# Rescheduling the statistics pipeline, moving all tap layout to GpSimd, and extending GpSimd's share of the early normalisation in a raw-semaphore GroupNorm and circular convolution kernel

A Trainium2 kernel in raw Bass, reviewed for correctness before it was run.

## The reference

~~~python
import numpy as np
import jax
import jax.numpy as jnp
def _softmax(x, axis=-1):
    return jax.nn.softmax(x, axis=axis)
def _gelu(x):
    return jax.nn.gelu(x, approximate=True)
def _silu(x):
    return jax.nn.silu(x)
def _sigmoid(x):
    return jax.nn.sigmoid(x)
def _layernorm(x, axis=-1, eps=1e-5):
    m = jnp.mean(x, axis=axis, keepdims=True)
    v = jnp.var(x, axis=axis, keepdims=True)
    return (x - m) / jnp.sqrt(v + eps)
def _scatter_add(tgt, idx, src, axis=0):
    return tgt.at[idx].add(src)
def _segment_sum(src, seg, n):
    return jax.ops.segment_sum(src, seg, n)
kernel_name = 'mk_conv_preact_d1_conv_nchw384_624409'
def setup_inputs(seed: int = 0):
    np.random.seed(seed)
    _w = jnp.asarray
    def _rec_inputs():
        import jax
        import jax.numpy as jnp
        _gk = jax.random.key(seed)
        x = -0.0001476 + 0.9999 * jax.random.normal(jax.random.fold_in(_gk, 1), (32, 384, 56, 56), jnp.float32)
        return x
    x = _rec_inputs()
    def _L0_conv_setup():
        import jax, jax.numpy as jnp
        import numpy as np
        B, C, H, W = (32, 384, 56, 56)
        key = jax.random.key(seed)
        k1, k2, k3 = jax.random.split(key, 3)
        x = jax.random.normal(k1, (B, C, H, W), dtype=jnp.float32)
        weight = jax.random.normal(k2, (C, 1, H, 1), dtype=jnp.float32) * 0.02
        bias = jax.random.normal(k3, (C,), dtype=jnp.float32)
        return {'x': x, 'weight': weight, 'bias': bias}
    _L0_conv_all = _L0_conv_setup()
    _L0_conv_in = {k: v for k, v in _L0_conv_all.items() if k in ('weight', 'bias', )}
    del _L0_conv_all
    return {
        "x": x,
        "L0_conv_weight": _L0_conv_in["weight"],
        "L0_conv_bias": _L0_conv_in["bias"],
    }
def reference(x, L0_conv_weight, L0_conv_bias):
    import jax
    import jax.numpy as jnp
    def _L0_conv_ref(x, weight, bias):
        import jax, jax.numpy as jnp
        import numpy as np
        B, C, H, W = (32, 384, 56, 56)
        x_cat = jnp.concatenate([x, x[:, :, :-1, :]], axis=2)
        out = jax.lax.conv_general_dilated(x_cat, weight, window_strides=(1, 1), padding='VALID', dimension_numbers=('NCHW', 'OIHW', 'NCHW'), feature_group_count=x.shape[1])
        return out + bias[None, :, None, None]
    def _gn(v, G=32, eps=1e-5):
        B_, C_, H_, W_ = v.shape
        g = v.reshape(B_, G, C_ // G, H_, W_)
        m = jnp.mean(g, axis=(2, 3, 4), keepdims=True)
        s = jnp.var(g, axis=(2, 3, 4), keepdims=True)
        return ((g - m) / jnp.sqrt(s + eps)).reshape(v.shape)
    def _ln_c(v, eps=1e-6):
        m = jnp.mean(v, axis=1, keepdims=True)
        s = jnp.var(v, axis=1, keepdims=True)
        return (v - m) / jnp.sqrt(s + eps)
    def _ln_t(v, eps=1e-5):
        m = jnp.mean(v, axis=-1, keepdims=True)
        s = jnp.var(v, axis=-1, keepdims=True)
        return (v - m) / jnp.sqrt(s + eps)
    def _to_tokens(v):
        B_, C_, H_, W_ = v.shape
        return v.reshape(B_, C_, H_ * W_).transpose(0, 2, 1)
    def _from_tokens(t, like):
        B_, C_, H_, W_ = like.shape
        return t.transpose(0, 2, 1).reshape(B_, C_, H_, W_)
    x = x + _L0_conv_ref(_gn(x), L0_conv_weight, L0_conv_bias)
    return x
_drawn_inputs = setup_inputs
def setup_inputs(seed=0):
    import zlib
    import numpy as np
    out = dict(_drawn_inputs(seed))
    spreads = {}
    factors = {}
    for name, (base, spread) in spreads.items():
        noise = np.random.default_rng([zlib.crc32(name.encode()), seed]).standard_normal(out[name].shape)
        drawn = base * np.exp(spread * noise) if base else spread * noise
        out[name] = jnp.asarray(drawn.astype(out[name].dtype))
    for name, factor in factors.items():
        out[name] = (out[name] * factor).astype(out[name].dtype)
    return out
~~~

## The kernel before

This version passed the check below.

~~~python
import itertools
from contextlib import ExitStack
import concourse.bass as bass
from concourse import mybir
ALU = mybir.AluOpType
ACT = mybir.ActivationFunctionType
AXIS = mybir.AxisListType
F32 = mybir.dt.float32
B, C, H, W = 32, 384, 56, 56
GROUPS = 32
CG = C // GROUPS
EPS = 1e-5
PAR = 2
P = 128
SIDE = P // PAR
QUARTER = SIDE // 2
LANES = ((4, 5, 6, 3), (0, 1, 2, 3))
SHARED = 3
SPARE_ROWS = ((3, QUARTER), (P - QUARTER + 3, P))
DATA = PAR * H
PIECES = ((0, P, 2, 0), (1, P, 4, 64), (35, 99, 4, 96))
WIDE = (3, P, 4)
WIDE_ROWS = 32
WIDE_SLOTS = (0, 1)
BP = 8
HALVES = 2
CH = CG // HALVES
ROW = CH * W
FREE = BP * ROW
N = BP * W
UNITS = GROUPS * B // (PAR * BP)
PER_GROUP = UNITS // GROUPS
COUNT = CG * H * W
SUBS = HALVES * BP * 2
BLOCK = SIDE * CG
TAPS = PAR * BLOCK
COPIES = 4
SPARED_TAPS = QUARTER * 3 // 4 * CG
FULL_TAPS = QUARTER * CG
HALF_TAPS = (SPARED_TAPS, FULL_TAPS)
SPARED_QUARTER = (0, 1)
XS = 6
NS = 2
RS = 4
BANKS = 6
KEEP = 4
LEAD_STATS = 3
LEAD_COEF = 2
LEAD_NORM = 1
LATE = 4
ACT_BATCHES = 5
POOL_HELPED = (0, 1)
DVE_HELPED = (UNITS - 2, UNITS - 1)
USUAL = {"sums": 0, "mean": 4, "negmean": 2, "deviations": 1, "variance": 6, "add_vars": 3, "root": 3, "newton": 2}
AT_START = ({"sums": 3, "mean": 8, "negmean": 5, "deviations": 4, "variance": 11, "add_vars": 5, "root": 5, "newton": 5},
            {"sums": 1, "mean": 5, "negmean": 3, "deviations": 2, "variance": 8, "add_vars": 4, "root": 4, "newton": 3})
DVE_CH = (0, 2, 4, 6, 8, 10)
ACT_CH = (1, 3, 5, 7, 9, 11)
def row_of(i):
    q, g, j = i // QUARTER, i % QUARTER // 4, i % 4
    return 8 * LANES[q][j] + g
def is_data(p):
    return not (p % 4 == 3 and any(a <= p < b for a, b in SPARE_ROWS))
def through(channels, u, c):
    return u * len(channels) + sum(k <= c for k in channels)
def place(step, u):
    return (AT_START[u] if u < len(AT_START) else USUAL)[step]
def build(nc, firsts, seconds, wide_firsts, wide_second, bias, out):
    with ExitStack() as ctx:
        def sb(name, shape):
            return ctx.enter_context(nc.sbuf_tensor(name, shape, F32))
        def psum(name, shape):
            return ctx.enter_context(nc.psum_tensor(name, shape, F32))
        def sem(name):
            return ctx.enter_context(nc.semaphore(name))
        xt_even = sb("xt_even", [P, XS // 2, HALVES, FREE + FULL_TAPS])
        xt_odd = sb("xt_odd", [P, XS // 2, HALVES, FREE])
        xn = sb("xn", [P, NS, HALVES, FREE])
        kept = sb("kept", [P, KEEP, N])
        runs = sb("runs", [P, 2, TAPS])
        bias_all = sb("bias_all", [P, C])
        neg_mean = sb("neg_mean", [P, P])
        avg = sb("avg", [P, P])
        avg_dev = sb("avg_dev", [P, P])
        eps = sb("eps", [P, 1])
        warm = sb("warm", [P, 1])
        three_halves = sb("three_halves", [P, BP])
        st = sb("st", [P, RS, HALVES, BP, 6])
        mpart = sb("mpart", [P, BP, 2])
        msum = sb("msum", [P, RS, BP])
        nmean = sb("nmean", [P, RS, BP])
        dev = sb("dev", [P, RS, SUBS])
        var = sb("var", [P, RS, BP])
        r0 = sb("r0", [P, RS, BP])
        hv = sb("hv", [P, BP])
        newt = sb("newt", [P, BP])
        rstd = sb("rstd", [P, RS, BP])
        shift = sb("shift", [P, RS, BP])
        conv = [psum(f"conv{p}", [P, 512]) for p in range(BANKS)]
        p_mean = psum("p_mean", [P, 512])
        p_var = psum("p_var", [P, 512])
        slot_zeroed = [sem(f"slot_zeroed{s}") for s in range(XS)]
        x_loaded = [[sem(f"x_loaded{s}_{h}") for h in range(HALVES)] for s in range(XS)]
        out_stored = [[sem(f"out_stored{s}_{h}") for h in range(HALVES)] for s in range(XS)]
        bias_loaded = sem("bias_loaded")
        consts_set = sem("consts_set")
        runs_zeroed = sem("runs_zeroed")
        taps_laid = sem("taps_laid")
        pool_link = sem("pool_link")
        stats_ready = sem("stats_ready")
        msum_ready = sem("msum_ready")
        mean_ready = sem("mean_ready")
        nmean_ready = sem("nmean_ready")
        dev_ready = sem("dev_ready")
        pvar_ready = sem("pvar_ready")
        var_ready = sem("var_ready")
        r0_ready = sem("r0_ready")
        coef_ready = sem("coef_ready")
        norm_ready = sem("norm_ready")
        pool_normed = sem("pool_normed")
        dve_normed = sem("dve_normed")
        conv_ready = sem("conv_ready")
        dve_taken = sem("dve_taken")
        act_evicted = sem("act_evicted")
        pool_added = sem("pool_added")
        def slot_of(u):
            tile = xt_odd if u % 2 else xt_even
            return tile[:, u % XS // 2, :, :]
        def x_of(u, part=slice(0, FREE)):
            return slot_of(u)[:, :, part]
        def channel_of(values, c):
            half = values[:, c // CH, :].rearrange("k (b c w) -> k b c w", b=BP, c=CH)
            return half[:, :, c % CH, :]
        def bias_of(u, c):
            k = u // PER_GROUP * CG + c
            return bias_all[:, k:k + 1]
        def kept_of(u, c):
            return kept[:, (through(ACT_CH, u, c) - 1) % KEEP, :].rearrange("k (b w) -> k b w", b=BP)
        def bank(c):
            return conv[c % BANKS][:, 0:N]
        def bank_bw(c):
            return bank(c).rearrange("k (b w) -> k b w", b=BP)
        def taps_source(g, par, h):
            side = slice(par * SIDE, (par + 1) * SIDE)
            return slot_of(g * PER_GROUP)[side, h, FREE:FREE + HALF_TAPS[h]].rearrange("k (t c) -> k t c", t=QUARTER // 4)
        def taps_place(g, par, h):
            side = slice(par * SIDE, (par + 1) * SIDE)
            at = par * BLOCK + SPARED_QUARTER[par ^ h] * FULL_TAPS
            places = runs[side, g % 2, at:at + FULL_TAPS].rearrange("k (t c) -> k t c", t=QUARTER // 4)
            return places[:, :, 0:HALF_TAPS[h] // (QUARTER // 4)]
        block = ctx.enter_context(nc.Block())
        @block.sync
        def _(sp):
            def load(n, h):
                if n >= UNITS:
                    return
                slot = n % XS
                if n >= XS:
                    sp.wait_ge(out_stored[slot][h], 16 * len(PIECES) * (n // XS))
                source, width = (seconds[n // 2, h], FREE) if n % 2 else (firsts[h][n // 2], FREE + HALF_TAPS[h])
                for a, b, step, row in PIECES[:2]:
                    sp.dma_start(slot_of(n)[a:b:step, h, 0:width], source[row:row + len(range(a, b, step))]
                                 ).then_inc(x_loaded[slot][h], 16)
                if n in WIDE_SLOTS:
                    a, b, step = WIDE
                    source = wide_second[h] if n % 2 else wide_firsts[h][:]
                    sp.dma_start(slot_of(n)[a:b:step, h, 0:width], source).then_inc(x_loaded[slot][h], 16)
                else:
                    a, b, step, row = PIECES[2]
                    sp.dma_start(slot_of(n)[a:b:step, h, 0:width], source[row:DATA]).then_inc(x_loaded[slot][h], 16)
            def store(u, h):
                last = (h + 1) * CH - 1
                sp.wait_ge(dve_taken, through(DVE_CH, u, last))
                sp.wait_ge(pool_added, through(ACT_CH, u, last))
                for a, b, step, row in PIECES:
                    sp.dma_start(out[u, row:row + len(range(a, b, step)), h, :], x_of(u)[a:b:step, h, :]
                                 ).then_inc(out_stored[u % XS][h], 16)
            for h in range(HALVES):
                load(0, h)
            for h in range(HALVES):
                load(1, h)
            sp.dma_start(bias_all[:], bias).then_inc(bias_loaded, 16)
            for n in range(2, XS):
                sp.wait_ge(slot_zeroed[n], 1)
                for h in range(HALVES):
                    load(n, h)
            for u in range(UNITS):
                for h in range(HALVES):
                    store(u, h)
                    if u >= 1:
                        load(u - 1 + XS, h)
            for s in range(XS):
                for h in range(HALVES):
                    sp.wait_ge(out_stored[s][h], 16 * len(PIECES) * len(range(s, UNITS, XS)))
        @block.gpsimd
        def _(pool):
            link = itertools.count(1)
            def chained(ins):
                ins.then_inc(pool_link, 1)
                pool.wait_ge(pool_link, next(link))
            part = 1.0 / (H * SUBS // BP)
            for m, value in ((neg_mean, -part), (avg, 1.0 / COUNT), (avg_dev, part)):
                chained(nc.gpsimd.memset(m[:], 0.0))
                for par in range(PAR):
                    side = slice(par * SIDE, (par + 1) * SIDE)
                    chained(nc.gpsimd.memset(m[side, side], value))
                for a, b in SPARE_ROWS:
                    chained(nc.gpsimd.memset(m[:, a:b:4], 0.0))
            nc.gpsimd.memset(three_halves[:], 1.5).then_inc(consts_set, 1)
            pool.wait_ge(consts_set, 2)
            nc.gpsimd.memset(slot_of(4), 0.0).then_inc(slot_zeroed[4], 1)
            nc.gpsimd.memset(slot_of(5), 0.0).then_inc(slot_zeroed[5], 1)
            def add_means(n):
                r = n % RS
                pool.wait_ge(stats_ready, n + 1)
                chained(nc.gpsimd.tensor_tensor(
                    mpart[:], st[:, r, 0, :, :].rearrange("k b (e f) -> k b e f", e=2)[:, :, :, 1],
                    st[:, r, 1, :, :].rearrange("k b (e f) -> k b e f", e=2)[:, :, :, 1], ALU.add))
                nc.gpsimd.tensor_tensor(msum[:, r, :], mpart[:, :, 0], mpart[:, :, 1], ALU.add
                                        ).then_inc(msum_ready, 1)
            def deviations(n):
                r = n % RS
                pool.wait_ge(nmean_ready, n + 1)
                d = dev[:, r, :].rearrange("k (h b e) -> k h b e", h=HALVES, b=BP)
                for h in range(HALVES):
                    means = st[:, r, h, :, :].rearrange("k b (e f) -> k b e f", e=2)[:, :, :, 1]
                    nm = nmean[:, r, :].rearrange("k (b o) -> k b o", o=1).broadcast_to([P, BP, 2])
                    ins = nc.gpsimd.tensor_tensor(d[:, h], means, nm, ALU.add)
                    ins.then_inc(pool_link, 1)
                    top = next(link)
                pool.wait_ge(pool_link, top)
                nc.gpsimd.tensor_tensor(dev[:, r, :], dev[:, r, :], dev[:, r, :], ALU.mult).then_inc(dev_ready, 1)
            def newton(n):
                r = n % RS
                pool.wait_ge(var_ready, n + 1)
                chained(nc.gpsimd.tensor_scalar(hv[:], var[:, r, :], EPS, -0.5, ALU.add, ALU.mult))
                pool.wait_ge(r0_ready, n + 1)
                chained(nc.gpsimd.tensor_tensor(newt[:], r0[:, r, :], r0[:, r, :], ALU.mult))
                chained(nc.gpsimd.tensor_tensor(newt[:], newt[:], hv[:], ALU.mult))
                chained(nc.gpsimd.tensor_tensor(newt[:], newt[:], three_halves[:], ALU.add))
                chained(nc.gpsimd.tensor_tensor(rstd[:, r, :], newt[:], r0[:, r, :], ALU.mult))
                nc.gpsimd.tensor_tensor(shift[:, r, :], nmean[:, r, :], rstd[:, r, :], ALU.mult
                                        ).then_inc(coef_ready, 1)
            def lay_out(g, h):
                u = g * PER_GROUP
                pool.wait_ge(x_loaded[u % XS][h], 16 * len(PIECES) * (u // XS + 1))
                nc.gpsimd.tensor_copy(taps_place(g, 0, h), taps_source(g, 0, h)).then_inc(taps_laid, 1)
            def normalize(n, b):
                pool.wait_ge(coef_ready, n + 1)
                part = slice(b * ROW, (b + 1) * ROW)
                nc.gpsimd.tensor_scalar(xn[:, n % NS, :, part], x_of(n, part), rstd[:, n % RS, b:b + 1],
                                        shift[:, n % RS, b:b + 1], ALU.mult, ALU.add).then_inc(pool_normed, 1)
            def add_x(u, c):
                pool.wait_ge(act_evicted, through(ACT_CH, u, c))
                cell = channel_of(x_of(u), c)
                nc.gpsimd.tensor_tensor(cell, cell, kept_of(u, c), ALU.add).then_inc(pool_added, 1)
            for n in range(LEAD_COEF):
                add_means(n)
                deviations(n)
                if n == 0:
                    pool.wait_ge(runs_zeroed, 1)
                    for h in range(HALVES):
                        lay_out(0, h)
                newton(n)
                if n == 0:
                    for b in range(ACT_BATCHES, BP):
                        normalize(0, b)
            for u in range(UNITS):
                n = u + LEAD_COEF
                for k, c in enumerate(ACT_CH):
                    add_x(u, c)
                    if k in (1, 2) and u % PER_GROUP == PER_GROUP - 1 and u + 1 < UNITS:
                        lay_out((u + 1) // PER_GROUP, k - 1)
                    if u == 0 and ACT_BATCHES + k < BP:
                        normalize(1, ACT_BATCHES + k)
                    if n < UNITS:
                        if k == place("sums", u):
                            add_means(n)
                        if k == place("deviations", u):
                            deviations(n)
                        if k == place("newton", u):
                            newton(n)
        @block.vector
        def _(dve):
            nc.vector.memset(eps[:], EPS).then_inc(consts_set, 1)
            nc.vector.memset(runs[:], 0.0).then_inc(runs_zeroed, 1)
            def stats(first, last):
                for at in range(first, min(last, UNITS * HALVES * BP)):
                    n, h, b = at // (HALVES * BP), at // BP % HALVES, at % BP
                    if b == 0:
                        dve.wait_ge(x_loaded[n % XS][h], 16 * len(PIECES) * (n // XS + 1))
                    ins = nc.vector.bn_stats(st[:, n % RS, h, b, :], x_of(n)[:, h, b * ROW:(b + 1) * ROW])
                    if h == HALVES - 1 and b == BP - 1:
                        ins.then_inc(stats_ready, 1)
            def normalize(n, b0, b1):
                dve.wait_ge(coef_ready, n + 1)
                dve.wait_ge(conv_ready, (n - NS + 1) * CG)
                for b in range(b0, b1):
                    part = slice(b * ROW, (b + 1) * ROW)
                    nc.vector.tensor_scalar(xn[:, n % NS, :, part], x_of(n, part), rstd[:, n % RS, b:b + 1],
                                            shift[:, n % RS, b:b + 1], ALU.mult, ALU.add).then_inc(dve_normed, 1)
            def add_vars(n):
                dve.wait_ge(pvar_ready, n + 1)
                parts = p_var[:, n % RS * SUBS:(n % RS + 1) * SUBS]
                nc.vector.tensor_reduce(var[:, n % RS, :], parts.rearrange("k (h b e) -> k b h e", h=HALVES, b=BP),
                                        AXIS.XY, ALU.add).then_inc(var_ready, 1)
            def take(u, c):
                dve.wait_ge(conv_ready, u * CG + c + 1)
                cell = channel_of(x_of(u), c)
                nc.vector.scalar_tensor_tensor(out=cell, in0=bank_bw(c), scalar=bias_of(u, c), in1=cell,
                                               op0=ALU.add, op1=ALU.add).then_inc(dve_taken, 1)
            ALL = HALVES * BP
            stats(0, ALL * 3 // 2)
            add_vars(0)
            stats(ALL * 3 // 2, ALL * 2)
            stats(ALL * 2, ALL * 2 + 6)
            add_vars(1)
            dve.wait_ge(bias_loaded, 16)
            ends = (0, 3, 6, 8, 11, 13, 16)
            at_start = ((38, 41, 44, 47, 50, 53, 56), (56, 60, 64, 68, 72, 74, 76))
            for u in range(UNITS):
                begin = (u + LEAD_STATS) * ALL - LATE
                parts = at_start[u] if u < len(at_start) else [begin + e for e in ends]
                for k, c in enumerate(DVE_CH):
                    if u < UNITS - LEAD_STATS:
                        stats(parts[k], parts[k + 1])
                    take(u, c)
                    if u + LEAD_COEF < UNITS and k == place("add_vars", u):
                        add_vars(u + LEAD_COEF)
                    if u + LEAD_NORM in DVE_HELPED and k == 0:
                        normalize(u + LEAD_NORM, ACT_BATCHES, BP)
                if u == UNITS - 1 - LEAD_STATS:
                    stats(begin + ALL, UNITS * ALL)
        @block.scalar
        def _(act):
            def negmean(n):
                act.wait_ge(mean_ready, n + 1)
                nc.scalar.copy(nmean[:, n % RS, :], p_mean[:, n % RS * BP:(n % RS + 1) * BP]
                               ).then_inc(nmean_ready, 1)
            def root(n):
                act.wait_ge(var_ready, n + 1)
                nc.scalar.activation(r0[:, n % RS, :], var[:, n % RS, :], ACT.Abs_reciprocal_sqrt, bias=eps[:, 0:1]
                                     ).then_inc(r0_ready, 1)
            def batches(n):
                return ACT_BATCHES if n in POOL_HELPED + DVE_HELPED else BP
            def normalize(n, b0, b1):
                if n >= UNITS or b0 >= batches(n):
                    return
                if b0 == 0:
                    act.wait_ge(coef_ready, n + 1)
                    if n >= NS:
                        act.wait_ge(conv_ready, (n - NS + 1) * CG)
                for b in range(b0, b1):
                    part = slice(b * ROW, (b + 1) * ROW)
                    ins = nc.scalar.activation(xn[:, n % NS, :, part], x_of(n, part), ACT.Identity,
                                               scale=rstd[:, n % RS, b:b + 1], bias=shift[:, n % RS, b:b + 1])
                if b1 == batches(n):
                    ins.then_inc(norm_ready, 1)
            def lay_out(g):
                u = g * PER_GROUP
                for h in range(HALVES):
                    act.wait_ge(x_loaded[u % XS][h], 16 * len(PIECES) * (u // XS + 1))
                    nc.scalar.copy(taps_place(g, 1, h), taps_source(g, 1, h)).then_inc(taps_laid, 1)
            def evict(u, c):
                act.wait_ge(conv_ready, u * CG + c + 1)
                if through(ACT_CH, u, c) > KEEP:
                    act.wait_ge(pool_added, through(ACT_CH, u, c) - KEEP)
                nc.scalar.activation(kept_of(u, c), bank_bw(c), ACT.Identity, bias=bias_of(u, c)
                                     ).then_inc(act_evicted, 1)
            for n in (2, 3):
                nc.scalar.memzero(slot_of(n)).then_inc(slot_zeroed[n], 1)
            act.wait_ge(consts_set, 2)
            nc.scalar.activation(warm[:], eps[:], ACT.Abs_reciprocal_sqrt)
            negmean(0)
            act.wait_ge(runs_zeroed, 1)
            lay_out(0)
            root(0)
            normalize(0, 0, 3)
            negmean(1)
            normalize(0, 3, ACT_BATCHES)
            root(1)
            act.wait_ge(bias_loaded, 16)
            ahead = ((0, 2), (2, 4), (4, 5), (5, 7), (7, 8), (8, 8))
            for u in range(UNITS):
                n, m = u + LEAD_NORM, u + LEAD_COEF
                for k, c in enumerate(ACT_CH):
                    normalize(n, *ahead[k])
                    if m < UNITS and k == place("negmean", u):
                        negmean(m)
                    evict(u, c)
                    if k == 4 and u % PER_GROUP == PER_GROUP - 1 and u + 1 < UNITS:
                        lay_out((u + 1) // PER_GROUP)
                    if m < UNITS and k == place("root", u):
                        root(m)
        @block.tensor
        def _(pe):
            def mean(n):
                pe.wait_ge(msum_ready, n + 1)
                nc.tensor.matmul(p_mean[:, n % RS * BP:(n % RS + 1) * BP], neg_mean[:], msum[:, n % RS, :],
                                 start=True, stop=True).then_inc(mean_ready, 1)
            def variance(n):
                r = n % RS
                dst = p_var[:, r * SUBS:(r + 1) * SUBS]
                squares = st[:, r].rearrange("k h b (e f) -> k (h b e) f", e=2)[:, :, 2]
                pe.wait_ge(dev_ready, n + 1)
                nc.tensor.matmul(dst, avg[:], squares, start=True, stop=False)
                nc.tensor.matmul(dst, avg_dev[:], dev[:, r, :], start=False, stop=True).then_inc(pvar_ready, 1)
            def convolve(u, c):
                if c == 0:
                    pe.wait_ge(norm_ready, u + 1)
                    if u in POOL_HELPED:
                        pe.wait_ge(pool_normed, (BP - ACT_BATCHES) * (POOL_HELPED.index(u) + 1))
                    if u in DVE_HELPED:
                        pe.wait_ge(dve_normed, (BP - ACT_BATCHES) * (DVE_HELPED.index(u) + 1))
                    if u % PER_GROUP == 0:
                        pe.wait_ge(taps_laid, COPIES * (u // PER_GROUP + 1))
                before = u * CG + c - BANKS
                if before >= 0:
                    v, k = before // CG, before % CG
                    if k in DVE_CH:
                        pe.wait_ge(dve_taken, through(DVE_CH, v, k))
                    else:
                        pe.wait_ge(act_evicted, through(ACT_CH, v, k))
                lay = runs[:, u // PER_GROUP % 2, :].rearrange("k (m c) -> k m c", c=CG)
                nc.tensor.matmul(bank(c), lay[:, :, c], channel_of(xn[:, u % NS, :, :], c), start=True, stop=True
                                 ).then_inc(conv_ready, 1)
            pe.wait_ge(consts_set, 2)
            for n in range(LEAD_COEF):
                mean(n)
                variance(n)
            for u in range(UNITS):
                n = u + LEAD_COEF
                for c in range(CG):
                    convolve(u, c)
                    if n < UNITS:
                        if c == place("mean", u):
                            mean(n)
                        if c == place("variance", u):
                            variance(n)
def kernel(x, L0_conv_weight, L0_conv_bias):
    import numpy as np
    import concourse.bacc as bacc
    from concourse.bass_utils import run_bass_kernel_spmd
    x = np.asarray(x)
    rows = np.array([row_of(p % SIDE) for a, b, step, _ in PIECES for p in range(a, b, step)])
    sides = np.array([p // SIDE for a, b, step, _ in PIECES for p in range(a, b, step)])
    xs = x.reshape(PER_GROUP, BP, PAR, GROUPS, HALVES, CH, H, W).transpose(3, 0, 2, 6, 4, 1, 5, 7)
    xs = np.ascontiguousarray(xs).reshape(UNITS, PAR, H, HALVES, FREE)
    placed = xs[:, sides, rows]
    w = np.asarray(L0_conv_weight).reshape(GROUPS, CG, H)
    side_rows = np.array([row_of(i) for i in range(SIDE)])
    lag = (rows[:, None] - side_rows[None, :]) % H
    ws = np.take(w, lag, axis=2).transpose(0, 2, 3, 1).reshape(GROUPS, DATA, PAR, QUARTER, CG)
    plain = [j for j in range(QUARTER) if j % 4 < 3]
    firsts = []
    for h in range(HALVES):
        taps = np.zeros((GROUPS, DATA, HALF_TAPS[h]), np.float32)
        for par in range(PAR):
            q = SPARED_QUARTER[par] if h == 0 else 1 - SPARED_QUARTER[par]
            mine = sides == par
            part = ws[:, mine, q][:, :, plain] if h == 0 else ws[:, mine, q]
            taps[:, mine] = part.reshape(GROUPS, mine.sum(), HALF_TAPS[h])
        firsts.append(np.ascontiguousarray(np.concatenate([placed[0::2, :, h], taps], axis=2)))
    seconds = np.ascontiguousarray(placed[1::2].transpose(0, 2, 1, 3))
    held = [is_data(p) for p in range(*WIDE)]
    def widened(piece):
        out = np.zeros((WIDE_ROWS,) + piece.shape[1:], np.float32)
        out[held] = piece
        return out
    wide_firsts = [widened(f[0, PIECES[2][3]:]) for f in firsts]
    wide_second = np.stack([widened(seconds[0, h, PIECES[2][3]:]) for h in range(HALVES)])
    bs = np.zeros((P, C), np.float32)
    bs[[is_data(p) for p in range(P)]] = np.asarray(L0_conv_bias)
    nc = bacc.Bacc("TRN2", target_bir_lowering=False, num_devices=1)
    arrays = {"first0": firsts[0], "first1": firsts[1], "seconds": seconds, "wide_first0": wide_firsts[0],
              "wide_first1": wide_firsts[1], "wide_second": wide_second, "bias": bs}
    ap = {k: nc.dram_tensor(k, a.shape, F32, kind="ExternalInput").ap() for k, a in arrays.items()}
    out = nc.dram_tensor("out", (UNITS, DATA, HALVES, FREE), F32, kind="ExternalOutput").ap()
    build(nc, (ap["first0"], ap["first1"]), ap["seconds"], (ap["wide_first0"], ap["wide_first1"]),
          ap["wide_second"], ap["bias"], out)
    got = run_bass_kernel_spmd(nc, [arrays], core_ids=[0]).results[0]["out"]
    y = np.empty((UNITS, PAR, H, HALVES, FREE), np.float32)
    y[:, sides, rows] = got
    got = y.reshape(GROUPS, PER_GROUP, PAR, H, HALVES, BP, CH, W).transpose(1, 5, 2, 0, 4, 6, 3, 7)
    return np.ascontiguousarray(got).reshape(B, C, H, W)
~~~

## The change

The change shortens the start and end of the run and relieves ScalarE. GpSimd now lays out the taps of both sides, group 1 already in the prologue and each later group one group ahead. GpSimd also normalises three batches of unit 2. The statistics steps get new places in the loop: unit 1's variance matmul moves behind the first convolutions, unit 2's variance sum and root move to the start of trip 1, and trip 61 has its own earlier placement.

~~~diff
--- before.py
+++ after.py
@@ -48,13 +48,17 @@
 LEAD_COEF = 2
 LEAD_NORM = 1
 LATE = 4
 ACT_BATCHES = 5
-POOL_HELPED = (0, 1)
+POOL_HELPED = (0, 1, 2)
 DVE_HELPED = (UNITS - 2, UNITS - 1)
-USUAL = {"sums": 0, "mean": 4, "negmean": 2, "deviations": 1, "variance": 6, "add_vars": 3, "root": 3, "newton": 2}
-AT_START = ({"sums": 3, "mean": 8, "negmean": 5, "deviations": 4, "variance": 11, "add_vars": 5, "root": 5, "newton": 5},
-            {"sums": 1, "mean": 5, "negmean": 3, "deviations": 2, "variance": 8, "add_vars": 4, "root": 4, "newton": 3})
+USUAL = {"sums": 0, "mean": 5, "negmean": 2, "deviations": 1, "variance": 8, "add_vars": 4, "root": 3, "newton": 2}
+SPECIAL = {
+    0: {"sums": 2, "mean": 11, "negmean": 5, "deviations": 4, "variance": 11, "add_vars": 6, "root": 6, "newton": 5},
+    1: {"sums": 1, "mean": 6, "negmean": 3, "deviations": 2, "variance": 9, "add_vars": 5, "root": 5, "newton": 4},
+    UNITS - 1 - LEAD_COEF: {"sums": 0, "mean": 3, "negmean": 2, "deviations": 1, "variance": 5, "add_vars": 3,
+                            "root": 3, "newton": 2},
+}
 DVE_CH = (0, 2, 4, 6, 8, 10)
 ACT_CH = (1, 3, 5, 7, 9, 11)
 def row_of(i):
     q, g, j = i // QUARTER, i % QUARTER // 4, i % 4
@@ -63,9 +67,9 @@
     return not (p % 4 == 3 and any(a <= p < b for a, b in SPARE_ROWS))
 def through(channels, u, c):
     return u * len(channels) + sum(k <= c for k in channels)
 def place(step, u):
-    return (AT_START[u] if u < len(AT_START) else USUAL)[step]
+    return SPECIAL.get(u, USUAL)[step]
 def build(nc, firsts, seconds, wide_firsts, wide_second, bias, out):
     with ExitStack() as ctx:
         def sb(name, shape):
             return ctx.enter_context(nc.sbuf_tensor(name, shape, F32))
@@ -240,14 +244,18 @@
                 chained(nc.gpsimd.tensor_tensor(newt[:], newt[:], three_halves[:], ALU.add))
                 chained(nc.gpsimd.tensor_tensor(rstd[:, r, :], newt[:], r0[:, r, :], ALU.mult))
                 nc.gpsimd.tensor_tensor(shift[:, r, :], nmean[:, r, :], rstd[:, r, :], ALU.mult
                                         ).then_inc(coef_ready, 1)
-            def lay_out(g, h):
+            def lay_out(g, par):
                 u = g * PER_GROUP
-                pool.wait_ge(x_loaded[u % XS][h], 16 * len(PIECES) * (u // XS + 1))
-                nc.gpsimd.tensor_copy(taps_place(g, 0, h), taps_source(g, 0, h)).then_inc(taps_laid, 1)
+                for h in range(HALVES):
+                    pool.wait_ge(x_loaded[u % XS][h], 16 * len(PIECES) * (u // XS + 1))
+                    nc.gpsimd.tensor_copy(taps_place(g, par, h), taps_source(g, par, h)).then_inc(taps_laid, 1)
+                pool.wait_ge(taps_laid, COPIES * g + HALVES * (par + 1))
             def normalize(n, b):
                 pool.wait_ge(coef_ready, n + 1)
+                if n >= NS:
+                    pool.wait_ge(conv_ready, (n - NS + 1) * CG)
                 part = slice(b * ROW, (b + 1) * ROW)
                 nc.gpsimd.tensor_scalar(xn[:, n % NS, :, part], x_of(n, part), rstd[:, n % RS, b:b + 1],
                                         shift[:, n % RS, b:b + 1], ALU.mult, ALU.add).then_inc(pool_normed, 1)
             def add_x(u, c):
@@ -258,29 +266,31 @@
                 add_means(n)
                 deviations(n)
                 if n == 0:
                     pool.wait_ge(runs_zeroed, 1)
-                    for h in range(HALVES):
-                        lay_out(0, h)
+                pool.wait_ge(dev_ready, n + 1)
+                for par in range(PAR):
+                    lay_out(n, par)
                 newton(n)
                 if n == 0:
                     for b in range(ACT_BATCHES, BP):
                         normalize(0, b)
             for u in range(UNITS):
-                n = u + LEAD_COEF
+                n, m = u + LEAD_NORM, u + LEAD_COEF
                 for k, c in enumerate(ACT_CH):
                     add_x(u, c)
-                    if k in (1, 2) and u % PER_GROUP == PER_GROUP - 1 and u + 1 < UNITS:
-                        lay_out((u + 1) // PER_GROUP, k - 1)
-                    if u == 0 and ACT_BATCHES + k < BP:
-                        normalize(1, ACT_BATCHES + k)
-                    if n < UNITS:
+                    if u % PER_GROUP == 0 and 0 < u < UNITS - PER_GROUP and k in (3, 4):
+                        pool.wait_ge(pool_added, through(ACT_CH, u, c))
+                        lay_out(u // PER_GROUP + 1, k - 3)
+                    if m < UNITS:
                         if k == place("sums", u):
-                            add_means(n)
+                            add_means(m)
                         if k == place("deviations", u):
-                            deviations(n)
+                            deviations(m)
                         if k == place("newton", u):
-                            newton(n)
+                            newton(m)
+                    if 0 < n and n in POOL_HELPED and ACT_BATCHES + k < BP:
+                        normalize(n, ACT_BATCHES + k)
         @block.vector
         def _(dve):
             nc.vector.memset(eps[:], EPS).then_inc(consts_set, 1)
             nc.vector.memset(runs[:], 0.0).then_inc(runs_zeroed, 1)
@@ -311,23 +321,24 @@
                                                op0=ALU.add, op1=ALU.add).then_inc(dve_taken, 1)
             ALL = HALVES * BP
             stats(0, ALL * 3 // 2)
             add_vars(0)
-            stats(ALL * 3 // 2, ALL * 2)
-            stats(ALL * 2, ALL * 2 + 6)
+            stats(ALL * 3 // 2, ALL * 2 + 6)
             add_vars(1)
             dve.wait_ge(bias_loaded, 16)
             ends = (0, 3, 6, 8, 11, 13, 16)
-            at_start = ((38, 41, 44, 47, 50, 53, 56), (56, 60, 64, 68, 72, 74, 76))
+            at_start = ((38, 42, 45, 48, 51, 54, 57), (57, 61, 65, 68, 71, 74, 76))
             for u in range(UNITS):
                 begin = (u + LEAD_STATS) * ALL - LATE
                 parts = at_start[u] if u < len(at_start) else [begin + e for e in ends]
                 for k, c in enumerate(DVE_CH):
                     if u < UNITS - LEAD_STATS:
                         stats(parts[k], parts[k + 1])
-                    take(u, c)
+                    if u == 1 and k == 0:
+                        add_vars(LEAD_COEF)
                     if u + LEAD_COEF < UNITS and k == place("add_vars", u):
                         add_vars(u + LEAD_COEF)
+                    take(u, c)
                     if u + LEAD_NORM in DVE_HELPED and k == 0:
                         normalize(u + LEAD_NORM, ACT_BATCHES, BP)
                 if u == UNITS - 1 - LEAD_STATS:
                     stats(begin + ALL, UNITS * ALL)
@@ -343,9 +354,9 @@
                                      ).then_inc(r0_ready, 1)
             def batches(n):
                 return ACT_BATCHES if n in POOL_HELPED + DVE_HELPED else BP
             def normalize(n, b0, b1):
-                if n >= UNITS or b0 >= batches(n):
+                if n >= UNITS or b0 >= min(b1, batches(n)):
                     return
                 if b0 == 0:
                     act.wait_ge(coef_ready, n + 1)
                     if n >= NS:
@@ -355,13 +366,8 @@
                     ins = nc.scalar.activation(xn[:, n % NS, :, part], x_of(n, part), ACT.Identity,
                                                scale=rstd[:, n % RS, b:b + 1], bias=shift[:, n % RS, b:b + 1])
                 if b1 == batches(n):
                     ins.then_inc(norm_ready, 1)
-            def lay_out(g):
-                u = g * PER_GROUP
-                for h in range(HALVES):
-                    act.wait_ge(x_loaded[u % XS][h], 16 * len(PIECES) * (u // XS + 1))
-                    nc.scalar.copy(taps_place(g, 1, h), taps_source(g, 1, h)).then_inc(taps_laid, 1)
             def evict(u, c):
                 act.wait_ge(conv_ready, u * CG + c + 1)
                 if through(ACT_CH, u, c) > KEEP:
                     act.wait_ge(pool_added, through(ACT_CH, u, c) - KEEP)
@@ -371,28 +377,26 @@
                 nc.scalar.memzero(slot_of(n)).then_inc(slot_zeroed[n], 1)
             act.wait_ge(consts_set, 2)
             nc.scalar.activation(warm[:], eps[:], ACT.Abs_reciprocal_sqrt)
             negmean(0)
-            act.wait_ge(runs_zeroed, 1)
-            lay_out(0)
             root(0)
-            normalize(0, 0, 3)
+            normalize(0, 0, ACT_BATCHES)
             negmean(1)
-            normalize(0, 3, ACT_BATCHES)
             root(1)
             act.wait_ge(bias_loaded, 16)
-            ahead = ((0, 2), (2, 4), (4, 5), (5, 7), (7, 8), (8, 8))
+            usual = ((0, 2), (2, 4), (4, 5), (5, 7), (7, 8), (8, 8))
+            second = ((0, 0), (0, 2), (2, 4), (4, 5), (5, 5), (5, 5))
             for u in range(UNITS):
                 n, m = u + LEAD_NORM, u + LEAD_COEF
+                if u == 1:
+                    root(LEAD_COEF)
                 for k, c in enumerate(ACT_CH):
-                    normalize(n, *ahead[k])
                     if m < UNITS and k == place("negmean", u):
                         negmean(m)
-                    evict(u, c)
-                    if k == 4 and u % PER_GROUP == PER_GROUP - 1 and u + 1 < UNITS:
-                        lay_out((u + 1) // PER_GROUP)
+                    normalize(n, *(second if u == 1 else usual)[k])
                     if m < UNITS and k == place("root", u):
                         root(m)
+                    evict(u, c)
         @block.tensor
         def _(pe):
             def mean(n):
                 pe.wait_ge(msum_ready, n + 1)
@@ -424,16 +428,18 @@
                 lay = runs[:, u // PER_GROUP % 2, :].rearrange("k (m c) -> k m c", c=CG)
                 nc.tensor.matmul(bank(c), lay[:, :, c], channel_of(xn[:, u % NS, :, :], c), start=True, stop=True
                                  ).then_inc(conv_ready, 1)
             pe.wait_ge(consts_set, 2)
-            for n in range(LEAD_COEF):
-                mean(n)
-                variance(n)
+            mean(0)
+            variance(0)
+            mean(1)
             for u in range(UNITS):
                 n = u + LEAD_COEF
                 for c in range(CG):
                     convolve(u, c)
                     if n < UNITS:
+                        if u == 0 and c == 1:
+                            variance(1)
                         if c == place("mean", u):
                             mean(n)
                         if c == place("variance", u):
                             variance(n)
~~~

## The check

The check is the build for the chip, then a run in the instruction-level simulator with its race detector on. The run must end, and the outputs must be finite and agree with the reference within bounds. The ways it can end:

A. it passes
B. a data race: two accesses to the same memory (SBUF, PSUM or DRAM) that nothing orders, a PSUM bank conflict among them
C. a semaphore race: a wait that different increments can meet, or an increment or clear that is not ordered with a wait and can change what the wait sees
D. deadlock or hang: instructions wait on each other for ever, whether the build finds the cycle, the simulator stops, or the run times out
E. NaN or inf turns up in an output or on the way
F. wrong values: finite, but they differ from the reference by more than the check allows
G. a read of memory that was never written or still holds another tile's data, or an access out of bounds
H. the build refuses the kernel: no space, an operand or instruction that the hardware rules do not allow, or a check of the builder such as low-precision accumulation
I. the chip stops the program with an error

## The review, before the run

**Tap layout.** This is the largest move and deserves the least trust.
- Groups 0 and 1 are laid out in the prologue. Trips u = 2, 4, ..., 60 lay out group `u // PER_GROUP + 1`, which is 2 to 31. Each group is laid out once, with four increments of `taps_laid`.
- GpSimd is now the only incrementer. It waits for `COPIES * g + HALVES * (par + 1)` after each side: 2, 4, 6, 8 and so on. PE's `COPIES * (u // PER_GROUP + 1)` can therefore only be met by the intended copies.
- At u = 2 group 2 overwrites `runs` half 0, last read by units 0 and 1. `add_x(2, 7)` has waited for ScalarE's eviction, which waited for `conv_ready` ≥ 32, so all 24 of those matmuls are done. Group 1 meanwhile reads half 1.
- The source waits for `x_loaded`. Unit 2g+6 reloads that slot only after the store of unit 2g, which follows convolutions that waited for `taps_laid`.
- `runs_zeroed` is waited for before the first copy, and PE inherits that order. ScalarE no longer touches `runs`, so its dropped wait is harmless.

**Normalisation of unit 2.**
- ScalarE's `second` covers batches 0 to 4 and signals at (4, 5). Pairs (0, 0) and (5, 5) return through `min(b1, batches(n))`. The prologue call (0, 5) signals once.
- GpSimd does batches 5 to 7 at k = 0, 1, 2 of trip 1. It waits for `coef_ready` ≥ 3 and `conv_ready` ≥ 12, so `xn` slot 0 is free.
- PE waits for `pool_normed` ≥ 3, 6, 9. The first increment for unit 2 follows `add_x(1, 1)`, hence PE's wait for 6.

**PSUM banks shared by units.**
- `p_var`: `variance(n)` waits for `dev_ready`. GpSimd runs `deviations(n)` after `newton(n-1)`, which waited for `var_ready`, so DVE's read of n-1 is over. This still holds for unit 1 inside trip 0 and for unit 2, whose newton ends trip 0.
- `p_mean`: `add_means(n)` follows `deviations(n-1)`, which waited for `nmean_ready`.
- The six convolution banks keep their old waits.

**Deadlock, prologue.** DVE's `add_vars(1)` now needs `variance(1)`, issued after `convolve(0, 1)`. Those two convolutions need `norm_ready` 1, `pool_normed` 3 and `taps_laid` 4. None depends on DVE's `take`, because banks 0 and 1 are fresh. `deviations(1)` needs `mean(1)`, which PE issues before the convolutions. There is no cycle.

**Deadlock, trips 0 and 1.** For unit 2 the chain runs:
- `mean` after `convolve(0, 11)`, then ScalarE `negmean` at k = 5
- GpSimd `deviations`, already waiting at k = 4, then `variance`
- `add_vars(2)` before `take(1, 0)`, `root(2)` before trip 1's evictions, then `newton(2)`

Place 6 of `add_vars` and `root` never matches, so neither runs twice. In trip 1, `variance(3)` after c = 9 needs `take(1, 2)` and `evict(1, 3)`, both earlier than the blocked `take(1, 10)` and `evict(1, 11)`.

**Deadlock, steady state.** `root` at k = 3 blocks `evict(u, 7)` and waits for `add_vars` at k = 4, which waits for `variance` after c = 8. `convolve(u, 8)` needs only `take(u, 2)`, and c = 7 needs `evict(u, 1)`. Both are done.

**Deadlock, trip 61.** Variance after c = 5 needs only trip 60's banks and `add_x(61, 3)`. `stats` for unit 63 completes at the end of trip 60.

**Counts and rings.** `at_start` runs 38 to 57 to 76, and trip 2 begins at 5·16 − 4 = 76. Statistics units are each covered once. `st`, `dev`, `var` and `rstd` at four slots are reused only after the waits above. `mpart` is protected by the `nmean_ready` wait.

**Operands and numerics.** The side-1 copy has the same views as ScalarE's had, and GpSimd touches no PSUM. Arithmetic, buffer sizes and initialisation are unchanged.

Chances: A 88, B 4, C 2, D 3, E 0.5, F 1, G 0.5, H 0.5, I 0.5.

Forecast: A

## The result

The version passed the check. It also gave the right result on a Trainium2 chip.

## An earlier try

An earlier version of this change failed with a data race:

~~~text
RaceCondition: Serialization hazard (Pool instruction with Q7 core 4 reading SBUF partitions 64-79 then Pool instruction with Q7 core 0 reading SBUF partitions 64-79): the earlier instruction is Pool instruction #67 and engine Pool is only synchronized with Pool instructions through #66 when the current instruction issues; two Q7 cores both reading, or both writing, the same 16 SBUF partitions at the same time can corrupt data and hang the Pool engine (seen on trn2 hardware). Make the Pool engine wait for the earlier instruction's completion before it issues the current one.
Earlier instruction:
I-1337 :  PL TensorTensor wait:S[pool_link]>=34 out=[dt.float32@dev_set+64:[[128, 128], [1, 32]]] in=[dt.float32@dev_set+64:[[128, 128], [1, 32]], dt.float32@dev_set+64:[[128, 128], [1, 32]]] op=AluOpType.mult  update:S[dev_ready]++1
Current instruction:
I-1340 :  PL TensorCopy wait:S[x_loaded2_0]>=48 out=[dt.float32@runs_set+199296:[[3072, 64], [48, 8], [1, 36]]] in=[dt.float32@xt_even_set+1188480:[[18432, 64], [1, 288]]]  update:S[taps_laid]++1
~~~

From that version to this one:

~~~diff
--- before.py
+++ after.py
@@ -267,9 +267,9 @@
                 deviations(n)
                 if n == 0:
                     pool.wait_ge(runs_zeroed, 1)
-                    pool.wait_ge(dev_ready, 1)
-                    for par in range(PAR):
-                        lay_out(0, par)
+                pool.wait_ge(dev_ready, n + 1)
+                for par in range(PAR):
+                    lay_out(n, par)
                 newton(n)
                 if n == 0:
                     for b in range(ACT_BATCHES, BP):
@@ -278,6 +278,9 @@
                 n, m = u + LEAD_NORM, u + LEAD_COEF
                 for k, c in enumerate(ACT_CH):
                     add_x(u, c)
+                    if u % PER_GROUP == 0 and 0 < u < UNITS - PER_GROUP and k in (3, 4):
+                        pool.wait_ge(pool_added, through(ACT_CH, u, c))
+                        lay_out(u // PER_GROUP + 1, k - 3)
                     if m < UNITS:
                         if k == place("sums", u):
                             add_means(m)
@@ -287,9 +290,6 @@
                             newton(m)
                     if 0 < n and n in POOL_HELPED and ACT_BATCHES + k < BP:
                         normalize(n, ACT_BATCHES + k)
-                    if u % PER_GROUP == 0 and u + PER_GROUP < UNITS and k in (3, 4):
-                        pool.wait_ge(pool_added, through(ACT_CH, u, c))
-                        lay_out(u // PER_GROUP + 1, k - 3)
         @block.vector
         def _(dve):
             nc.vector.memset(eps[:], EPS).then_inc(consts_set, 1)
~~~

## Which parts matter

Each of these was run through the same check:

- the change without its part at lines 244 to 263 (from `def lay_out(g, h):`) of the kernel before: deadlocked ("DeadlockException: Deadlock detected! / simulate(): machine quiescent with 54 timeline(s) still parked — deadlock: /   core 0 I-1288: parked on SemWait { wait: SyncWait { sync_type: semaphore, id: 141, ant_name: Some("var_ready"), wait_mode: sem_ge_imm, wait_value: Some(2), wait_reg: None }, receive_overhead_ns: 35 }")
- the change without its part at lines 269 to 316 (from `n = u + LEAD_COEF`) of the kernel before: failed with a data race ("RaceCondition: Serialization hazard (Pool instruction with Q7 core 4 reading SBUF partitions 64-79 then Pool instruction with Q7 core 0 reading SBUF partitions 64-79): the earlier instruction is Pool instruction #83 and engine Pool is only synchronized with Pool instructions through #81 when the current instruction issues; two Q7 cores both reading, or both writing, the same 16 SBUF partitions at the same time can corrupt data and hang the Pool engine (seen on trn2 hardware). Make the Pool engine wait for the earlier instruction's completion before it is")
- the change without its part at lines 347 to 363 (from `if n >= UNITS or b0 >= batches(n):`) of the kernel before: passed the check

## Why

The riskiest place is the tap layout of side 1, which moved from ScalarE to GpSimd. `taps_place(g, 1, h)` and `taps_source(g, 1, h)` cover partitions 64 to 127, and nearly all other GpSimd work covers all 128.

In the race message, Q7 core 4 reads partitions 64-79 for the 128-partition instruction, and core 0 reads the same partitions for the copy. The GPSIMD Engine Reference page of the Trainium skill states that consecutive Pool instructions are no barrier between Q7 cores. Program order on GpSimd is therefore not enough around a side-1 copy. Side 0 starts at partition 0, so by the same mapping it would shift no core.

The earlier try shows the slip. Its `TensorTensor` waits for `pool_link` ≥ 34. The set-up chain gives 15, each of units 0 and 1 gives 8, and unit 2 gives one in `add_means` and two in `deviations`. That makes 34, so the instruction is the squaring at the end of `deviations(2)`, in trip 0 at k = 4. The copy waits for `x_loaded2_0` ≥ 48 and starts at partition 64, so it is the h = 0 copy of `lay_out(1, 1)`. The wait before it was for `add_x(0, 9)`, which precedes `deviations(2)`, so the squaring was left uncovered.

The passing version orders its side-1 copies in three ways, the third unchanged from the earlier try:
- In the prologue, `pool.wait_ge(dev_ready, n + 1)` waits for the squaring just before the copies, now for both groups.
- In the loop, `pool.wait_ge(pool_added, through(ACT_CH, u, c))` and `lay_out` directly follow `add_x`, with no Pool work between.
- `pool.wait_ge(taps_laid, COPIES * g + HALVES * (par + 1))` at the end of `lay_out` keeps the next 128-partition instruction from starting early.

Leaving out lines 269 to 316 brings back the old loop, with `lay_out` after an unwaited `add_x`, and gives the same kind of race. The message says #83 was unsynchronised and #81 was the last covered. That fits `lay_out(1, 1)` in trip 1: the chained `mpart` add, then the `msum` add, then `add_x(1, 5)`. The printed message stops before the instructions, so this is a reading, not proof.

The second risk is the number of copies. Leaving out lines 244 to 263 restores a `lay_out` that copies only side 0, and a prologue that lays out only group 0. ScalarE's calls are gone too, so `taps_laid` stops at 2.
- PE stands at `convolve(0, 0)`, waiting for 4. `variance(1)` comes after `convolve(0, 1)` in PE's order.
- DVE's `add_vars(1)` therefore never gets `pvar_ready` 2, and `var_ready` stays at 1.
- GpSimd stands at `newton(1)`, which comes before its next `lay_out` in the loop.

The reported park on `var_ready` ≥ 2 fits `newton(1)`. In the passing version both sides of group 0 come before `newton(0)`, so PE has its 4.

For GpSimd's batches of unit 2 the new `pool.wait_ge(conv_ready, (n - NS + 1) * CG)`, here 12, states an order on the `xn` slot that `add_x(1, 1)` just before it has already brought: it waited for ScalarE's eviction, which waited for `conv_ready` ≥ 14. Omitting only that wait was not run.

Leaving out lines 347 to 363 passes. There `min(b1, batches(n))` matters only for the pair (0, 0) at u = 1. Without it ScalarE merely waits earlier for `coef_ready` and `conv_ready` and normalises nothing. The rest of that part is an unused helper.

The evidence does not isolate the new entries of `SPECIAL` and `USUAL`, the late `variance(1)`, or any single wait. Those were not run separately and rest on reading the code. No speed is shown.

## On a chip

This version also gave the right result on a Trainium2 chip, as the result states. One correct run does not show every relative timing of the engines and Q7 cores, and for the rejected order the race message says such overlap can corrupt data and hang the Pool engine on hardware. Whether the earlier try would in fact fail on a chip is not run.

## The review in hindsight

The forecast was right, and tap layout was rightly named as the place deserving least trust. Its counting holds: four increments per group, PE's waits for multiples of 4, and the prologue chain in which `variance(1)` needs `taps_laid` 4. The run without lines 244 to 263 fails at that chain.

There is one real gap. The review wrote "The side-1 copy has the same views as ScalarE's had, and GpSimd touches no PSUM." That is true, but equal views do not by themselves make the move between engines harmless. The review never asked which Q7 core handles partition 64 in a copy that starts there, or what orders that copy against the preceding 128-partition Pool instruction.

Three waits answer this: `pool.wait_ge(dev_ready, n + 1)`, the `pool_added` wait before `lay_out`, and the `taps_laid` wait at its end. The review mentioned only the last, and only for PE's semaphore count. Nothing written in the review addresses the earlier try's fault.

## What to carry to other kernels

When work on a partition range that does not start at 0 moves to GpSimd, list the Pool instructions just before and after it and find a completion wait on each side. Consecutive Pool instructions are no barrier between Q7 cores, and a wait on an older instruction leaves anything issued after it uncovered. When copies move between engines, recount the increments against every wait, because a missing pair can surface as a deadlock on another semaphore.
